# A change to a kernel

A Trainium2 kernel in raw Bass. Each change is traced through the code before it is run; then its result is given, and at the end why.

## The inputs

The reference program's inputs, by name, type and shape:

~~~text
L0_attn_x: float32 [8, 512, 256]
L0_attn_w_dq: float32 [192, 256]
L0_attn_w_uq: float32 [256, 192]
L0_attn_w_dkv: float32 [64, 256]
L0_attn_w_uk: float32 [256, 64]
L0_attn_w_uv: float32 [256, 64]
L0_attn_w_qr: float32 [1024, 192]
L0_attn_w_kr: float32 [1024, 256]
L0_attn_w_out: float32 [256, 256]
L0_ffn_gate_weight: float32 [32, 256]
L0_ffn_gate_up_proj: float32 [32, 192, 256]
L0_ffn_down_proj: float32 [32, 256, 96]
L0_ffn_merge_groups: int32 [32]
L0_ffn_dominant_experts: int32 [8]
L0_c: float32 [8, 256]
L0_wmod: float32 [256, 1536]
~~~

## The kernel

This version passes the check below. Parts that the changes do not touch are left out, as marked.

~~~python
from contextlib import ExitStack
import numpy as np
import concourse.bass as bass
from concourse import mybir
ALU = mybir.AluOpType
ACT = mybir.ActivationFunctionType
AX_X = mybir.AxisListType.X
F32 = mybir.dt.float32
F32R = mybir.dt.float32r
BF16 = mybir.dt.bfloat16
I32 = mybir.dt.int32
P = 128
B, S, E = 8, 512, 256
H, HD, RD = 16, 16, 64
HALF = RD // 2
CQ, CKV = 192, 64
HG = 4
NG = H // HG
DK = RD + HD
TT = S // P
EC = E // P
SCALE = float(1.0 / np.sqrt(DK))
EPS = 1e-5
NX, TOPK, G, FI = 32, 8, 8, 96
FT = G * FI // P
NROPE = 2 * P
NQ = NG * NROPE + H * HD
MASKED = -1.0e30
ST_TILES = []
# ... lines 30 to 33 left out
NTILE = len(ST_TILES)
PT_COLS = HG * 2 * P
PT_RING = 2
ST_JOBS = [(u, h, min(HG, 512 // t[2])) for u, t in enumerate(ST_TILES) for h in range(0, HG, min(HG, 512 // t[2]))]
NST = len(ST_JOBS)
MAX_JOBS = []
for _h in (0, 2):
    MAX_JOBS += [[(_h, 3)], [(_h, 0), (_h, 2)], [(_h + 1, 3)], [(_h + 1, 0), (_h + 1, 2)], [(_h, 1), (_h + 1, 1)]]
NMAX = len(MAX_JOBS)
MAX_FROM = 2
FULL_RING, PROB_RING, OT_BANKS = 4, 2, 2
INNER_RING = 4
HV = HD + 1
DOWN_PIECES = [[(a, min((a // P + 1) * P, (g + 1) * FI) - a)
                for a in sorted({g * FI, (((g + 1) * FI - 1) // P) * P}) if a >= g * FI] for g in range(G)]
FUSE = [(c, at, min(512, NQ - at)) for c in range(EC) for at in range(0, NQ, 512)]
def project_steps(ahead, g, between=()):
    out = [("rope", ahead, g, 0), ("rotate", ahead, g, 0), *between, ("rope", ahead, g, 1), ("rotate", ahead, g, 1)]
    return out + ([("content", ahead, g)] if g % 2 == 0 else [])
def attend_steps(g, maxima, between={}):
    out, at = [], 0
    for n in range(NST):
        out.append(("score", 0, g, n))
        u = ST_JOBS[n][0]
        if u > 0 and (n + 1 == NST or ST_JOBS[n + 1][0] > u):
            out.append(("value", 0, g, u - 1))
        if n >= MAX_FROM:
            take = len(maxima) * (n - MAX_FROM + 1) // (NST - 1 - MAX_FROM)
            out += maxima[at:take]
            at = take
        out += between.get(n, [])
    return out + [("value", 0, g, NTILE - 1)]
def all_maxima(ahead, g):
    return [("maxima", ahead, g, i) for i in range(NMAX)]
def setup_steps():
    out = [("stats1", 0), ("fuse", 0), ("norm1", 0)] + [("fuse", i) for i in range(1, len(FUSE))]
    out += [("silu",), ("mod",), ("split_keys",), ("turn1", 0, 0), ("turn1", 0, 1), ("gates",)]
    out += [("latent", 0)] + project_steps(0, 0) + [("heads", 0, 0), ("values", 0, 0), ("values", 0, 1)]
    out += project_steps(0, 1) + [("heads", 0, 1)]
    out += [("rope", 0, 2, 0), ("rotate", 0, 2, 0), ("spread",)]
    maxima = all_maxima(0, 0)
    for k in range(EC):
        out += maxima[5 * k:5 * k + 5] + [("split_ffn", k)]
    return out + [("rope", 0, 2, 1), ("shift", 0, 0), ("rotate", 0, 2, 1), ("content", 0, 2)]
def body_steps(last):
    def next_batch(*steps):
        return [] if last else list(steps)
    out = [("loads", 0)] + next_batch(("load_next", 1))
    out += attend_steps(0, all_maxima(0, 1), {6: next_batch(("stats1", 1))})
    out += [("shift", 0, 1), ("heads", 0, 2)] + project_steps(0, 3) + [("attn_out", 0, 0)]
    out += attend_steps(1, all_maxima(0, 2), {4: next_batch(("norm1", 1)),
                                              8: next_batch(("turn1", 1, 0), ("turn1", 1, 1))})
    out += [("shift", 0, 2), ("heads", 0, 3)]
    out += next_batch(("latent", 1), *project_steps(1, 0)) + [("attn_out", 0, 1)]
    out += attend_steps(2, all_maxima(0, 3)) + [("shift", 0, 3)] + next_batch(("heads", 1, 0))
    out += next_batch(*project_steps(1, 1)) + [("attn_out", 0, 2)]
    out += attend_steps(3, next_batch(*all_maxima(1, 0))) + next_batch(("shift", 1, 0), ("heads", 1, 1))
    out += [("attn_out", 0, 3)]
    out += next_batch(("values", 1, 0), ("values", 1, 1), ("rope", 1, 2, 0), ("rotate", 1, 2, 0))
    out += [("mix", 0, 0), ("mix", 0, 1), ("stats2", 0), ("norm2", 0)]
    out += next_batch(("content", 1, 2)) + [("turn2", 0, 0), ("turn2", 0, 1)]
    out += next_batch(("rope", 1, 2, 1), ("rotate", 1, 2, 1))
    out += [("logits", 0, 0), ("logits", 0, 1), ("top", 0)]
    out += [("gate", 0, 0), ("up", 0, 0), ("gate", 0, 1), ("up", 0, 1), ("turn_w", 0), ("gate", 0, 2), ("up", 0, 2)]
# ... lines 98 to 102 left out
def banks_of(step):
    kind = step[0]
    if kind in ("rope", "content"):
        return 2
    return int(kind in ("mod", "gates", "turn1", "turn2", "fuse", "latent", "values", "maxima", "shift",
                        "logits", "gate", "up", "turn_w", "weigh"))
def ring_places(steps):
    place, n = {}, 0
    for s in steps:
        for i in range(banks_of(s)):
            place[(*s, i) if banks_of(s) > 1 else s] = n
            n += 1
    return place, n
SETUP, FIRST, LAST = setup_steps(), body_steps(False), body_steps(True)
PLACES = {}
for _name, _steps in (("setup", SETUP), ("body", FIRST), ("last", LAST)):
    PLACES[_name] = ring_places(_steps)
NSETUP, NBODY = PLACES["setup"][1], PLACES["body"][1]
assert NBODY % FULL_RING == 0
class Count:
    def __init__(self, sem, per, by=1):
        self.sem, self.per, self.by = sem, per, by
    def at(self, b, ahead, k):
        return b * (self.per * self.by) + (ahead * self.per + k + 1) * self.by
def block_program(nc, x, wu_t, w_dq, wk_t, wdkv_t, wuk_t, wuv_t, wo_p, gw_t, gup_t, dn_t, groups, chosen,
                  c_t, wmod, cos_t, sin_t, out):
    gates_dram = nc.dram_tensor("gates_scratch", [B, 2 * E], F32, kind="Internal").ap()
    ctx = ExitStack()
    with ctx:
        def sb(name, shape, dt=F32):
            return ctx.enter_context(nc.sbuf_tensor(name, shape, dt))
        def sem(name):
            return ctx.enter_context(nc.semaphore(name))
        wq_hi, wq_lo = sb("wq_hi", [P, EC, NQ], F32R), sb("wq_lo", [P, EC, NQ], F32R)
        wk_hi, wk_lo = sb("wk_hi", [P, EC, NG * NROPE], F32R), sb("wk_lo", [P, EC, NG * NROPE], F32R)
        wd_hi, wd_lo = sb("wd_hi", [P, EC, CKV], F32R), sb("wd_lo", [P, EC, CKV], F32R)
        gu_hi, gu_lo = sb("gu_hi", [P, EC, 2 * G * FI], F32R), sb("gu_lo", [P, EC, 2 * G * FI], F32R)
        gw_hi, gw_lo = sb("gw_hi", [P, EC, NX], F32R), sb("gw_lo", [P, EC, NX], F32R)
        wuk, wuv = sb("wuk", [CKV, E]), sb("wuv", [CKV, E])
        wo = sb("wo", [P, NG, E])
        dn = sb("dn", [P, FT, E])
        spread = sb("spread", [2 * NX, G * FI], F32R)
        table = sb("table", [P, 2, S])
        modT = sb("modT", [P, 8, B])
        gate_bc = sb("gate_bc", [P, 2 * E])
        ident, ident_b = sb("ident", [P, P]), sb("ident_b", [P, P], BF16)
        mask_qk, mask_kq = sb("mask_qk", [P, P], BF16), sb("mask_kq", [P, P], BF16)
        half_neg = sb("half_neg", [P, TT])
        xn = sb("xn", [P, TT, E])
        xr = sb("xr", [P, TT, E])
        hf = xn[:, :, :].rearrange("p (c t) e -> p c (t e)", c=EC)
        h1_hi, h1_lo = sb("h1_hi", [P, EC, S], F32R), sb("h1_lo", [P, EC, S], F32R)
        ckv = sb("ckv", [CKV, S])
        vals = sb("vals", [P, TT, H * HV + 32 - HV])
        h2_hi, h2_lo = sb("h2_hi", [P, EC, S], F32R), sb("h2_lo", [P, EC, S], F32R)
        rot = sb("rot", [P, 2, 2, 4, S])
        con = sb("con", [P, 2, 2, S])
        qh = sb("qh", [P, 2, HG, S], F32R)
        kh = sb("kh", [P, 2, HG, S], F32R)
        pt = sb("pt", [P, PT_RING * PT_COLS])
        inner = pt[:, :].rearrange("p (k s) -> p k s", k=INNER_RING)
        on = sb("on", [P, NG, S])
        small = sb("small", [P, 128])
        sum2 = hf[:, 0, :].rearrange("p (t e) -> p t e", t=2)
        wT = sb("wT", [2 * NX, S], F32R)
        mcol = sb("mcol", [P, 2, HG * TT])
        nm = sb("nm", [HG * TT, 2, P])
        stat, mv = small[:, 0:24].rearrange("p (t k) -> p t k", t=TT), small[:, 24:32].rearrange("p (t k) -> p t k", t=TT)
        veps, rstd = small[:, 32:36], small[:, 36:40]
        lg = sb("lg", [P, TT, NX])
# ... lines 173 to 177 left out
        ct = sb("ct", [P, EC, B])
        gid = small[0:2 * NX, 100:101]
        idx_sb = sb("idx_sb", [1, G], I32)
        grp_i = sb("grp_i", [2 * NX, 1], I32)
        def flat(tile, dims="p a b s"):
            return tile.rearrange(f"{dims} -> {dims[0]} ({dims[2:]})")
        gu_st = [room[:, 0:2 * G * FI] for room in (pt[:, :], flat(on[:, :, :], "p g s"))]
        wk_st = [flat(xr[:, :, :], "p t e"), flat(con[:, :, :, :])[:, 0:NG * NROPE]]
        gnum = flat(con[:, :, :, :])[:, NG * NROPE:NG * NROPE + G * FI]
        rot_flat, at = flat(rot[:, :, :, :, :], "p a b k s"), [0]
        gates, gates_abs = (room[0:B, 2 * G * FI:2 * G * FI + 2 * E] for room in (pt[:, :], flat(on[:, :, :], "p g s")))
        def staged(chunks, n):
            at[0] += chunks * n
            return rot_flat[:, at[0] - chunks * n:at[0]].rearrange("p (c n) -> p c n", c=chunks)
        wu_st, wdq_st, wd_st, gw_st = staged(2, NQ), staged(2, E), staged(EC, CKV), staged(EC, NX)
        wmod_st = staged(EC, 6 * E)
        assert at[0] <= 2 * 2 * 4 * S
        full = [ctx.enter_context(nc.psum_tensor(f"full{i}", [P, 512], F32)) for i in range(FULL_RING)]
        prob = [ctx.enter_context(nc.psum_tensor(f"prob{i}", [P, 512], F32)) for i in range(PROB_RING)]
        ot = [ctx.enter_context(nc.psum_tensor(f"ot{i}", [P, 512], F32)) for i in range(OT_BANKS)]
        ld_x, ld_mod, ld_q, ld_k, ld_tab, ld_small, ld_ffn, ld_idx = (
            sem(n) for n in ("ld_x", "ld_mod", "ld_q", "ld_k", "ld_tab", "ld_small", "ld_ffn", "ld_idx"))
        x_loaded = Count(sem("x_loaded"), 1, 16)
# ... lines 201 to 204 left out
        NHD = 6
# ... lines 206 to 216 left out
        hi_ready = [Count(sem(f"h{i}_hi_ready"), EC) for i in (1, 2)]
        lo_ready = [Count(sem(f"h{i}_lo_ready"), EC) for i in (1, 2)]
        rotated = Count(sem("rotated"), 2 * NG)
        max_read = Count(sem("max_read"), NG * NMAX)
        sums_moved = Count(sem("sums_moved"), NG)
        sums_inverted = Count(sem("sums_inverted"), NG)
        attn_ready = Count(sem("attn_ready"), NG)
        mix_gated = Count(sem("mix_gated"), 2)
        mix_added = Count(sem("mix_added"), 2)
        logits_read = Count(sem("logits_read"), 2)
        row_max = Count(sem("row_max"), 1)
        logits_shifted = Count(sem("logits_shifted"), 1)
        top_found = Count(sem("top_found"), 1)
# ... lines 230 to 248 left out
        consts_ready, pool_setup = sem("consts_ready"), sem("pool_setup")
        turned = [Count(sem(f"h{i}_modulated"), EC) for i in (1, 2)]
        latent_ready = Count(sem("latent_ready"), 1)
        vals_ready = Count(sem("vals_ready"), 2)
# ... lines 253 to 260 left out
        def full_value(b, part, place):
            if part == "setup":
                return place + 1
            return b * NBODY + (NSETUP + place + 1)
        def bank(part, place):
            return full[(place if part == "setup" else NSETUP + place) % FULL_RING]
        def wait_full(e, b, part, step):
            place = PLACES[part][0][step]
            e.wait_ge(full_sem, full_value(b, part, place))
            return bank(part, place)
        def wait(e, count, b, ahead, k):
            v = count.at(b, ahead, k)
            if not isinstance(v, int) or v > 0:
                e.wait_ge(count.sem, v)
        def wait_alone(e, count, b, ahead, k):
            wait(e, count, b, ahead, k)
            e.sem_inc(waits_passed, 1)
# ... lines 278 to 294 left out
        ORDER = {part: sorted(PLACES[part][0], key=PLACES[part][0].get) for part in PLACES}
        SETUP_READ = {("mod",): (mod_read, 1), ("gates",): (gates_read, 1),
                      **{("fuse", i): (fuse_read, i + 1) for i in range(len(FUSE))}}
        def take_bank(e, b, part, step):
# ... lines 299 to 308 left out
            if prev is not None:
                if prev in SETUP_READ:
                    e.wait_ge(*SETUP_READ[prev])
                else:
                    count, ahead, k = reader(prev)
                    wait(e, count, b, ahead + shift, k)
            return bank(part, place)
        def parts(program):
            def run(e):
                program(e, 0, "setup", SETUP)
                program(e, 0, "body", FIRST)
                with e.Fori(1, B - 1) as b:
                    program(e, b, "body", FIRST)
                program(e, B - 1, "last", LAST)
            return run
        def head_value(b, ahead, g):
            ahead, g = ahead + g // NG, g % NG
            return g % 2, ahead, g // 2
        def wait_parity(e, counts, b, ahead, g):
            par, ahead, k = head_value(b, ahead, g)
            wait(e, counts[par], b, ahead, k)
        block = ctx.enter_context(nc.Block())
        @block.sync
        def _(sp):
            def x_rows(b, ahead):
                return x[bass.ds(b + ahead, 1), :, :].rearrange("o (t p) e -> p (o t) e", p=P)
# ... lines 335 to 348 left out
            sp.dma_start(wuk[:, :], wuk_t).then_inc(ld_small, 16)
            sp.dma_start(wuv[:, :], wuv_t).then_inc(ld_small, 16)
            sp.dma_start(wo[:, :, :], wo_p.rearrange("g p e -> p g e")).then_inc(ld_small, 16)
            sp.dma_start(grp_i[0:NX, :], groups).then_inc(ld_small, 16)
            sp.dma_start(grp_i[NX:2 * NX, :], groups).then_inc(ld_small, 16)
# ... lines 354 to 364 left out
            sp.wait_ge(gates_ready, 1)
            sp.dma_start(gates_dram, gates).then_inc(gates_stored, 16)
            sp.wait_ge(gates_stored, 16)
            sp.wait_ge(key_ones, 1)
            def program(sp, b, part, steps):
                for step in steps:
                    kind, ahead = step[0], step[1] if len(step) > 1 else 0
                    if kind == "heads":
                        g = step[2]
                        par = g % 2
                        wait_alone(sp, prob_filled, b, ahead, (g - 2) * NST + NST - 1)
                        for t, dst in ((0, kh), (1, qh)):
                            wait_alone(sp, rope_ready, b, ahead, 2 * g + t)
                            for half, slot in ((0, 0), (1, 2)):
                                sp.dma_start(dst[half * HALF:(half + 1) * HALF, par, :, :].bitcast(F32),
                                             rot[:, par, t, slot, :]).then_inc(heads_loaded[par].sem, 16)
                        row, pair = (g % 2) * HG * HD, g // 2
                        for t, dst in ((0, kh), (1, qh)):
                            wait_alone(sp, con_ready, b, ahead, 2 * pair + t)
                            sp.dma_start(dst[RD:DK, par, :, :].bitcast(F32), con[row:row + HG * HD, pair, t, :])\
                              .then_inc(heads_loaded[par].sem, 16)
                    elif kind == "shift":
                        g = step[2]
                        wait_alone(sp, nm_ready, b, ahead, g)
                        sp.dma_start(qh[DK:DK + 1, g % 2, :, :].bitcast(F32).rearrange("o h (q t) -> o h q t", q=TT),
                                     nm[:, g % 2, :]).then_inc(shift_loaded[g % 2].sem, 16)
                    elif kind == "loads":
                        wait_alone(sp, stored, b, ahead - 1, 0)
                        wait_alone(sp, down_gated, b, ahead - 1, 1)
                        sp.dma_start(xr[:, :, :], x_rows(b, ahead)).then_inc(res_loaded.sem, 16)
                        sp.dma_start(gate_bc[:, :], gates_dram[bass.ds(b + ahead, 1), :].broadcast_to([P, 2 * E]))\
                          .then_inc(gate_loaded.sem, 16)
                    elif kind == "load_next":
                        if isinstance(b, int) and b == 0:
                            wait_alone(sp, lo_ready[0], b, 0, 1)
                        else:
                            wait_alone(sp, lo_ready[1], b, -1, 1)
                        sp.dma_start(xn[:, :, :], x_rows(b, ahead)).then_inc(x_loaded.sem, 16)
                    elif kind == "store":
                        wait_alone(sp, down_added, b, ahead, 1)
                        sp.dma_start(out[bass.ds(b + ahead, 1), :, :].rearrange("o (t p) e -> p (o t) e", p=P),
                                     xr[:, :, :]).then_inc(stored.sem, 16)
            parts(program)(sp)
            sp.wait_ge(stored.sem, 16 * B)
        @block.gpsimd
        def _(pool):
            pool.memset(ident[:, :], 0.0).then_inc(pool_setup, 1)
            pool.memset(mask_qk[:, :], 0.0).then_inc(pool_setup, 1)
            pool.memset(mask_kq[:, :], 0.0).then_inc(pool_setup, 1)
            pool.memset(half_neg[:, :], -0.5)
            pool.memset(vals[:, :, :], 1.0)
            pool.wait_ge(pool_setup, 3)
            pool.affine_select(out=ident[:, :], in_=ident[:, :], compare_op=ALU.not_equal, fill=1.0, base=0,
                               pattern=[[-1, P]], channel_multiplier=1).then_inc(pool_setup, 1)
            pool.affine_select(out=mask_qk[:, :], in_=mask_qk[:, :], compare_op=ALU.is_ge, fill=MASKED, base=0,
                               pattern=[[-1, P]], channel_multiplier=1)
            pool.affine_select(out=mask_kq[:, :], in_=mask_kq[:, :], compare_op=ALU.is_ge, fill=MASKED, base=0,
                               pattern=[[1, P]], channel_multiplier=-1)
            pool.iota(gnum.rearrange("p (g i) -> p g i", g=G), pattern=[[1, G], [0, FI]], base=0,
                      channel_multiplier=0, allow_small_or_imprecise_dtypes=True).then_inc(pool_setup, 1)
            pool.wait_ge(pool_setup, 5)
            pool.tensor_copy(ident_b[:, :], ident[:, :]).then_inc(consts_ready, 1)
            def program(pool, b, part, steps):
                for step in steps:
                    kind, ahead = step[0], step[1] if len(step) > 1 else 0
                    if kind in ("norm1", "norm2"):
                        i = int(kind[-1]) - 1
                        wait(pool, var_ready[i], b, ahead, 0)
                        pool.tensor_tensor(rstd, veps, half_neg[:, :], ALU.pow).then_inc(rstd_ready[i].sem, 1)
                    elif kind == "rotate":
                        g, t = step[2:]
                        room = rot[:, g % 2, t, :, :]
                        wait(pool, rotated, b, ahead, 2 * g + t)
                        pool.tensor_tensor(room[:, 0, :], room[:, 0, :], room[:, 3, :], ALU.subtract)
                        pool.tensor_tensor(room[:, 2, :], room[:, 2, :], room[:, 1, :], ALU.add)\
                            .then_inc(rope_ready.sem, 1)
            parts(program)(pool)
        @block.scalar
        def _(sc):
            def program(sc, b, part, steps):
                for step in steps:
# ... lines 446 to 449 left out
                    elif kind == "split_keys":
                        sc.wait_ge(ld_k, 64)
                        sc.activation(wd_hi[:, :, :], wd_st, ACT.Copy).then_inc(keys_hi_ready, 1)
                        for k in range(EC):
                            sc.activation(wk_hi[:, k, :], wk_st[k], ACT.Copy).then_inc(keys_hi_ready, 1)
                        sc.activation(gw_hi[:, :, :], gw_st, ACT.Copy).then_inc(keys_hi_ready, 1)
                    elif kind == "fuse":
                        i = step[1]
                        ps = wait_full(sc, b, part, step)
                        ec, c0, n = FUSE[i]
                        sc.activation(wq_hi[:, ec, c0:c0 + n], ps[:, 0:n], ACT.Copy).then_inc(fuse_hi_ready, 1)
                    elif kind == "split_ffn":
                        k = step[1]
                        sc.wait_ge(ld_ffn, 16 * (EC * G + sum(map(len, DOWN_PIECES))))
                        sc.activation(gu_hi[:, k, :], gu_st[k], ACT.Copy).then_inc(ffn_hi_ready, 1)
                    elif kind == "loads" and part == "body" and isinstance(b, int):
                        sc.wait_ge(ffn_split, EC)
# ... lines 467 to 476 left out
                    elif kind == "latent":
                        wait(sc, vals_ready, b, ahead - 1, 1)
                        ps = wait_full(sc, b, part, step)
                        sc.activation(ckv[:, :], ps[0:CKV, :], ACT.Copy).then_inc(latent_ready.sem, 1)
                    elif kind == "values":
                        i = step[2]
                        wait(sc, value_added, b, ahead, -1)
                        if part == "setup" and i == 0:
                            sc.wait_ge(pool_setup, 4)
                        ps = wait_full(sc, b, part, step)
                        sc.activation(vals[:, 2 * i:2 * i + 2, 0:H * HV].rearrange("p t (h d) -> p t h d", h=H)[:, :, :, 0:HD],
                                      ps[:, :].rearrange("p (t h d) -> p t h d", t=2, h=H), ACT.Copy)\
                          .then_inc(vals_ready.sem, 1)
                    elif kind == "content":
                        g = step[2]
                        wait_parity(sc, heads_loaded, b, ahead - 1, g - 3 + NG)
                        if part == "setup" and g == 2:
                            sc.wait_ge(spread_ready, 1)
                        for t in range(2):
                            ps = wait_full(sc, b, part, (*step, t))
                            sc.activation(con[:, g // 2, t, :], ps[:, :], ACT.Copy).then_inc(con_ready.sem, 1)
                    elif kind == "shift":
                        g = step[2]
# ... lines 500 to 504 left out
                    elif kind == "score":
# ... lines 506 to 508 left out
                        at, cols = (u % PT_RING) * PT_COLS + h0 * w, nh * w
                        wait(sc, value_added, b, ahead, g * NTILE + u - PT_RING)
                        wait(sc, prob_filled, b, ahead, g * NST + n)
                        sc.activation(pt[:, at:at + cols], prob[(g * NST + n) % PROB_RING][:, 0:cols], ACT.Exp,
# ... lines 513 to 516 left out
                    elif kind == "turn_w":
                        ps = wait_full(sc, b, part, step)
                        sc.activation(wT[0:NX, :], ps[0:NX, :], ACT.Copy).then_inc(wT_hi_ready.sem, 1)
                    elif kind == "gate":
                        k = step[2]
# ... lines 522 to 527 left out
        def _(ve):
            chained = [0]
            def chain(instruction):
                chained[0] += 1
                instruction.then_inc(setup_chain, 1)
                ve.wait_ge(setup_chain, chained[0])
            ve.memset(kh[64:P, :, :, :].bitcast(F32), 1.0)
            ve.memset(qh[64:P, :, :, :].bitcast(F32), 0.0).then_inc(key_ones, 1)
            def program(ve, b, part, steps):
                for step in steps:
                    kind, ahead = step[0], step[1] if len(step) > 1 else 0
                    if kind == "silu":
                        ve.wait_ge(tanh_c_ready, 1)
                        chain(ve.scalar_tensor_tensor(scT[:, :, :], scT[:, :, :], 1.0, ct[:, :, :], ALU.add, ALU.mult))
                        ve.tensor_scalar(scT[:, :, :], scT[:, :, :], 0.5, None, ALU.mult).then_inc(silu_ready, 1)
                    elif kind == "split_keys":
                        ve.wait_ge(keys_hi_ready, 2 + EC)
# ... lines 545 to 556 left out
                    elif kind == "gates":
# ... lines 558 to 560 left out
                        ve.sem_inc(gates_read, 1)
                        chain(ve.scalar_tensor_tensor(gates_abs, gates_abs, -1.0, gates_abs,
                                                      ALU.mult, ALU.max))
                        chain(ve.tensor_scalar(gates_abs, gates_abs, 0.25, None, ALU.max))
                        ve.scalar_tensor_tensor(gates, gates, -1.0, gates_abs,
                                                ALU.add, ALU.mult).then_inc(gates_ready, 1)
                    elif kind == "spread":
                        ve.wait_ge(ld_small, 16 * 5)
                        ve.wait_ge(pool_setup, 5)
                        chain(ve.tensor_copy(gid, grp_i[:, :]))
                        ve.tensor_scalar(spread[:, :], gnum[0:2 * NX, :], gid, None, ALU.is_equal)\
                          .then_inc(spread_ready, 1)
                    elif kind == "fuse":
                        i = step[1]
                        ps = wait_full(ve, b, part, step)
# ... lines 576 to 579 left out
                    elif kind == "split_ffn":
                        k = step[1]
                        ve.wait_ge(ffn_hi_ready, k + 1)
                        ve.tensor_tensor(gu_lo[:, k, :], gu_st[k], gu_hi[:, k, :], ALU.subtract).then_inc(ffn_split, 1)
                    elif kind in ("stats1", "stats2"):
                        i = int(kind[-1]) - 1
# ... lines 586 to 594 left out
                        wait(ve, aggregated[i], b, ahead, 0)
                        ve.tensor_scalar(veps, mv[:, :, 1], EPS, None, ALU.add).then_inc(var_ready[i].sem, 1)
                    elif kind in ("norm1", "norm2"):
                        i = int(kind[-1]) - 1
# ... lines 599 to 612 left out
                    elif kind == "rotate":
# ... lines 614 to 617 left out
                        for half in range(2):
                            ps = wait_full(ve, b, part, ("rope", *step[1:], half))
                            last = ve.tensor_tensor(rot[:, g % 2, t, 2 * half:2 * half + 2, :],
                                                    ps[:, :].unsqueeze(1).broadcast_to([P, 2, S]), table[:, :, :],
                                                    ALU.mult)
                        last.then_inc(rotated.sem, 1)
                    elif kind == "maxima":
# ... lines 625 to 634 left out
                        else:
                            for h, q in pieces:
                                w = (q + 1) * P
                                last = ve.reduce_max(mcol[:, g % 2, h * TT + q:h * TT + q + 1], ps[:, at:at + w], AX_X)
                                at += w
                        last.then_inc(max_read.sem, 1)
                    elif kind == "attn_out":
                        g = step[2]
                        o = ot[g % OT_BANKS]
                        wait_alone(ve, value_added, b, ahead, g * NTILE + NTILE - 1)
                        ve.stream_shuffle(on[:, g, :], o[:, :], [HD] * 32).then_inc(sums_moved.sem, 1)
                        wait(ve, sums_moved, b, ahead, g)
                        ve.reciprocal(on[:, g, :], on[:, g, :]).then_inc(sums_inverted.sem, 1)
                        wait(ve, sums_inverted, b, ahead, g)
                        ve.tensor_tensor(on[:, g, :], o[:, :], on[:, g, :], ALU.mult).then_inc(attn_ready.sem, 1)
                    elif kind == "mix":
                        i = step[2]
                        if i == 0:
                            wait(ve, gate_loaded, b, ahead, 0)
                            wait(ve, res_loaded, b, ahead, 0)
                        wait(ve, mix_filled, b, ahead, i)
                        ps = ot[i]
                        gate = gate_bc[:, 0:E].unsqueeze(1).broadcast_to([P, 2, E])
                        ve.tensor_tensor(sum2[:, :, :], ps[:, :].rearrange("p (t e) -> p t e", t=2), gate, ALU.mult)\
# ... lines 659 to 672 left out
                    elif kind == "top":
# ... lines 674 to 687 left out
                        wait(ve, top_summed, b, ahead, 0)
                        ve.reciprocal(rden, den).then_inc(sum_inverted.sem, 1)
                        wait(ve, top_removed, b, ahead, 0)
                        ve.scalar_tensor_tensor(rest[:, :, :], rest[:, :, :], 0.0, ex[:, :, :], ALU.is_lt, ALU.mult)\
# ... lines 692 to 714 left out
                    elif kind == "weigh":
# ... lines 716 to 718 left out
                        room = inner[:, k % INNER_RING, :]
                        ve.tensor_tensor(room, room, ps[:, :], ALU.mult).then_inc(inner_ready.sem, 1)
                    elif kind == "join":
                        i = step[2]
# ... lines 723 to 733 left out
        def _(pe):
            def three(ps, whi, wlo, xhi, xlo, ready=lambda c: None):
                for c in range(EC):
                    ready(c)
                    pe.matmul(ps, wlo(c), xhi(c), start=c == 0, stop=False)
                    pe.matmul(ps, whi(c), xlo(c), start=False, stop=False)
                    last = pe.matmul(ps, whi(c), xhi(c), start=False, stop=c == EC - 1)
                return last
            def columns(hi, lo, c0, n):
                return (lambda c: hi[:, c, c0:c0 + n]), (lambda c: lo[:, c, c0:c0 + n])
            rows1 = (lambda c: h1_hi[:, c, :]), (lambda c: h1_lo[:, c, :])
            rows2 = (lambda c: h2_hi[:, c, :]), (lambda c: h2_lo[:, c, :])
            def program(pe, b, part, steps):
                for step in steps:
# ... lines 748 to 831 left out
                    elif kind == "shift":
                        g = step[2]
                        wait(pe, max_read, b, ahead, g * NMAX + NMAX - 1)
                        ps = take_bank(pe, b, part, step)
                        pe.transpose(ps[0:HG * TT, 0:P], mcol[:, g % 2, :], ident[:, :]).then_inc(full_sem, 1)
                    elif kind == "score":
                        g, n = step[2:]
# ... lines 839 to 845 left out
                        for i in range(nh):
# ... lines 847 to 849 left out
                            if diagonal:
                                last = pe.matmul(ps[:, at:at + P], ident_b[:, :], mask_kq[:, :],
                                                 start=False, stop=True)
                        last.then_inc(prob_sem, 1)
                    elif kind == "value":
                        g, u = step[2:]
                        if u == 0:
                            wait(pe, vals_ready, b, ahead, 1)
                            wait(pe, attn_ready, b, ahead, g - OT_BANKS)
                            if g < OT_BANKS:
                                wait(pe, down_gated, b, ahead - 1, g)
                        jobs = [n for n in range(NST) if ST_JOBS[n][0] == u]
                        wait(pe, exp_ready, b, ahead, g * NST + jobs[-1])
                        o = ot[g % OT_BANKS]
                        j, q0, w, _ = ST_TILES[u]
                        final = u == NTILE - 1 or ST_TILES[u + 1][0] == 0
                        for h in range(HG):
                            at, v0 = (u % PT_RING) * PT_COLS + h * w, (HG * g + h) * HV
                            last = pe.matmul(o[32 * h:32 * h + 32, q0:q0 + w], vals[:, j, v0:v0 + 32],
                                             pt[:, at:at + w], start=j == 0, stop=final)
                        last.then_inc(value_added.sem, 1)
                    elif kind == "mix":
                        i = step[2]
                        for t in range(2):
                            tok = (2 * i + t) * P
                            for g in range(NG):
                                if (i, t) == (0, 0):
                                    wait(pe, attn_ready, b, ahead, max(g, NG - OT_BANKS))
                                last = pe.matmul(ot[i][:, t * E:(t + 1) * E], on[:, g, tok:tok + P], wo[:, g, :],
                                                 start=g == 0, stop=g == NG - 1)
                        last.then_inc(mix_filled.sem, 1)
                    elif kind == "logits":
                        i = step[2]
                        ps = take_bank(pe, b, part, step)
                        for t in range(2):
                            tok = (2 * i + t) * P
                            last = three(ps[:, t * NX:(t + 1) * NX],
                                         lambda c: h2_hi[:, c, tok:tok + P], lambda c: h2_lo[:, c, tok:tok + P],
# ... lines 888 to 890 left out
                    elif kind in ("gate", "up"):
# ... lines 892 to 895 left out
                        at = (kind == "up") * G * FI + k * P
                        three(ps[:, :], *columns(gu_hi, gu_lo, at, P), *rows2).then_inc(full_sem, 1)
                    elif kind == "turn_w":
                        wait(pe, weights_ready, b, ahead, 0)
# ... lines 900 to 922 left out
_OUT = (B, S, E)
def kernel(L0_attn_x, L0_attn_w_dq, L0_attn_w_uq, L0_attn_w_dkv, L0_attn_w_uk, L0_attn_w_uv, L0_attn_w_qr,
# ... lines 925 to 928 left out
    def rope_rows(w):
        w = np.asarray(w)
        return w.reshape(NG, HG, 2, HALF, w.shape[1]).transpose(0, 2, 3, 1, 4).reshape(NG * NROPE, w.shape[1])
    def content_rows(w):
        w = np.asarray(w)
        return w.reshape(NG, HG, HD, w.shape[1]).transpose(0, 2, 1, 3).reshape(H * HD, w.shape[1])
    inv_freq = (1.0 / 10000.0 ** (np.arange(0, RD, 2, dtype=np.float32) / np.float32(RD))).astype(np.float32)
    angle = inv_freq[:, None] * np.arange(S, dtype=np.float32)[None, :]
    wo = np.asarray(L0_attn_w_out).T.reshape(NG, HG, HD, E)
    data = {
        "x": np.asarray(L0_attn_x),
        "wu_t": np.concatenate([rope_rows(L0_attn_w_qr), content_rows(L0_attn_w_uq)]).T,
        "w_dq": np.asarray(L0_attn_w_dq),
        "wk_t": rope_rows(L0_attn_w_kr).T,
        "wdkv_t": np.asarray(L0_attn_w_dkv).T,
        "wuk_t": content_rows(L0_attn_w_uk).T,
        "wuv_t": np.asarray(L0_attn_w_uv).T,
        "wo_p": np.concatenate([wo, np.zeros_like(wo)], axis=2).reshape(NG, P, E),
        "gw_t": np.asarray(L0_ffn_gate_weight).T,
        "gup_t": np.asarray(L0_ffn_gate_up_proj).transpose(0, 2, 1),
        "dn_t": np.asarray(L0_ffn_down_proj).transpose(0, 2, 1),
        "groups": np.asarray(L0_ffn_merge_groups).reshape(NX, 1),
        "chosen": np.asarray(L0_ffn_dominant_experts).reshape(1, G),
        "c_t": np.asarray(L0_c).T,
        "wmod": np.asarray(L0_wmod),
        "cos_t": np.repeat(np.cos(angle), HG, axis=0),
        "sin_t": np.repeat(np.sin(angle), HG, axis=0),
# ... lines 956 to 958 left out
    for name, a in data.items():
        a = np.ascontiguousarray(a)
        arrays[f"{name}_dram"] = a
        args.append(nc.dram_tensor(f"{name}_dram", a.shape, mybir.dt.from_np(a.dtype), kind="ExternalInput").ap())
    out = nc.dram_tensor("out_dram", _OUT, F32, kind="ExternalOutput").ap()
# ... lines 964 to 967 left out
~~~

## The check

Each version is built for the chip and then run in the instruction-level simulator with its race detector on. The run must end, and the outputs must be finite and agree with the reference within bounds. A version can fail by a data race, a semaphore race, a deadlock, NaN or inf, wrong values, a read of memory that it has not written, or a refusal by the build. The simulator fills memory that was never written with NaN and refuses most reads of bytes that still belong to an earlier tile.

## Change 1, to the kernel above

~~~diff
--- before.py
+++ after.py
@@ -43,12 +43,13 @@
 MAX_FROM = 2
 FULL_RING, PROB_RING, OT_BANKS = 4, 2, 2
 INNER_RING = 4
-HV = HD + 1
+HV = 2 * HD
+NPAIR = NG // 2
 DOWN_PIECES = [[(a, min((a // P + 1) * P, (g + 1) * FI) - a)
                 for a in sorted({g * FI, (((g + 1) * FI - 1) // P) * P}) if a >= g * FI] for g in range(G)]
 FUSE = [(c, at, min(512, NQ - at)) for c in range(EC) for at in range(0, NQ, 512)]
 def project_steps(ahead, g, between=()):
-    out = [("rope", ahead, g, 0), ("rotate", ahead, g, 0), *between, ("rope", ahead, g, 1), ("rotate", ahead, g, 1)]
+    out = [("rope", ahead, g, 0), *between, ("rotate", ahead, g, 0), ("rope", ahead, g, 1), ("rotate", ahead, g, 1)]
     return out + ([("content", ahead, g)] if g % 2 == 0 else [])
 def attend_steps(g, maxima, between={}):
     out, at = [], 0
@@ -62,7 +63,9 @@
             out += maxima[at:take]
             at = take
         out += between.get(n, [])
-    return out + [("value", 0, g, NTILE - 1)]
+    return out
+def last_value(g):
+    return [("value", 0, g, NTILE - 1)]
 def all_maxima(ahead, g):
     return [("maxima", ahead, g, i) for i in range(NMAX)]
 def setup_steps():
@@ -80,14 +83,14 @@
         return [] if last else list(steps)
     out = [("loads", 0)] + next_batch(("load_next", 1))
     out += attend_steps(0, all_maxima(0, 1), {6: next_batch(("stats1", 1))})
-    out += [("shift", 0, 1), ("heads", 0, 2)] + project_steps(0, 3) + [("attn_out", 0, 0)]
+    out += [("shift", 0, 1), ("heads", 0, 2)] + project_steps(0, 3, last_value(0)) + [("attn_out", 0, 0)]
     out += attend_steps(1, all_maxima(0, 2), {4: next_batch(("norm1", 1)),
                                               8: next_batch(("turn1", 1, 0), ("turn1", 1, 1))})
     out += [("shift", 0, 2), ("heads", 0, 3)]
-    out += next_batch(("latent", 1), *project_steps(1, 0)) + [("attn_out", 0, 1)]
+    out += next_batch(("latent", 1)) + last_value(1) + next_batch(*project_steps(1, 0)) + [("attn_out", 0, 1)]
     out += attend_steps(2, all_maxima(0, 3)) + [("shift", 0, 3)] + next_batch(("heads", 1, 0))
-    out += next_batch(*project_steps(1, 1)) + [("attn_out", 0, 2)]
-    out += attend_steps(3, next_batch(*all_maxima(1, 0))) + next_batch(("shift", 1, 0), ("heads", 1, 1))
+    out += next_batch(*project_steps(1, 1, last_value(2))) + ([] if not last else last_value(2)) + [("attn_out", 0, 2)]
+    out += attend_steps(3, next_batch(*all_maxima(1, 0))) + last_value(3) + next_batch(("shift", 1, 0), ("heads", 1, 1))
     out += [("attn_out", 0, 3)]
     out += next_batch(("values", 1, 0), ("values", 1, 1), ("rope", 1, 2, 0), ("rotate", 1, 2, 0))
     out += [("mix", 0, 0), ("mix", 0, 1), ("stats2", 0), ("norm2", 0)]
@@ -139,7 +142,7 @@
         gu_hi, gu_lo = sb("gu_hi", [P, EC, 2 * G * FI], F32R), sb("gu_lo", [P, EC, 2 * G * FI], F32R)
         gw_hi, gw_lo = sb("gw_hi", [P, EC, NX], F32R), sb("gw_lo", [P, EC, NX], F32R)
         wuk, wuv = sb("wuk", [CKV, E]), sb("wuv", [CKV, E])
-        wo = sb("wo", [P, NG, E])
+        wo = sb("wo", [P, NPAIR, E])
         dn = sb("dn", [P, FT, E])
         spread = sb("spread", [2 * NX, G * FI], F32R)
         table = sb("table", [P, 2, S])
@@ -153,7 +156,8 @@
         hf = xn[:, :, :].rearrange("p (c t) e -> p c (t e)", c=EC)
         h1_hi, h1_lo = sb("h1_hi", [P, EC, S], F32R), sb("h1_lo", [P, EC, S], F32R)
         ckv = sb("ckv", [CKV, S])
-        vals = sb("vals", [P, TT, H * HV + 32 - HV])
+        vals = sb("vals", [P, TT, 2, H // 2, HV])
+        keep = sb("keep", [P, 2])
         h2_hi, h2_lo = sb("h2_hi", [P, EC, S], F32R), sb("h2_lo", [P, EC, S], F32R)
         rot = sb("rot", [P, 2, 2, 4, S])
         con = sb("con", [P, 2, 2, S])
@@ -161,7 +165,8 @@
         kh = sb("kh", [P, 2, HG, S], F32R)
         pt = sb("pt", [P, PT_RING * PT_COLS])
         inner = pt[:, :].rearrange("p (k s) -> p k s", k=INNER_RING)
-        on = sb("on", [P, NG, S])
+        on_room = sb("on", [P, NPAIR + 1, S])
+        on, norm = on_room[:, 0:NPAIR, :], on_room[:, NPAIR, :]
         small = sb("small", [P, 128])
         sum2 = hf[:, 0, :].rearrange("p (t e) -> p t e", t=2)
         wT = sb("wT", [2 * NX, S], F32R)
@@ -181,16 +186,16 @@
         grp_i = sb("grp_i", [2 * NX, 1], I32)
         def flat(tile, dims="p a b s"):
             return tile.rearrange(f"{dims} -> {dims[0]} ({dims[2:]})")
-        gu_st = [room[:, 0:2 * G * FI] for room in (pt[:, :], flat(on[:, :, :], "p g s"))]
+        gu_st = [room[:, 0:2 * G * FI] for room in (pt[:, :], flat(on_room[:, :, :], "p g s"))]
         wk_st = [flat(xr[:, :, :], "p t e"), flat(con[:, :, :, :])[:, 0:NG * NROPE]]
         gnum = flat(con[:, :, :, :])[:, NG * NROPE:NG * NROPE + G * FI]
         rot_flat, at = flat(rot[:, :, :, :, :], "p a b k s"), [0]
-        gates, gates_abs = (room[0:B, 2 * G * FI:2 * G * FI + 2 * E] for room in (pt[:, :], flat(on[:, :, :], "p g s")))
         def staged(chunks, n):
             at[0] += chunks * n
             return rot_flat[:, at[0] - chunks * n:at[0]].rearrange("p (c n) -> p c n", c=chunks)
         wu_st, wdq_st, wd_st, gw_st = staged(2, NQ), staged(2, E), staged(EC, CKV), staged(EC, NX)
         wmod_st = staged(EC, 6 * E)
+        gates, gates_abs = pt[0:B, 2 * G * FI:2 * G * FI + 2 * E], staged(1, 2 * E)[0:B, 0, :]
         assert at[0] <= 2 * 2 * 4 * S
         full = [ctx.enter_context(nc.psum_tensor(f"full{i}", [P, 512], F32)) for i in range(FULL_RING)]
         prob = [ctx.enter_context(nc.psum_tensor(f"prob{i}", [P, 512], F32)) for i in range(PROB_RING)]
@@ -220,7 +225,8 @@
         max_read = Count(sem("max_read"), NG * NMAX)
         sums_moved = Count(sem("sums_moved"), NG)
         sums_inverted = Count(sem("sums_inverted"), NG)
-        attn_ready = Count(sem("attn_ready"), NG)
+        normalised = Count(sem("normalised"), NG)
+        pair_ready = Count(sem("pair_ready"), NPAIR)
         mix_gated = Count(sem("mix_gated"), 2)
         mix_added = Count(sem("mix_added"), 2)
         logits_read = Count(sem("logits_read"), 2)
@@ -412,8 +418,10 @@
             pool.memset(mask_qk[:, :], 0.0).then_inc(pool_setup, 1)
             pool.memset(mask_kq[:, :], 0.0).then_inc(pool_setup, 1)
             pool.memset(half_neg[:, :], -0.5)
-            pool.memset(vals[:, :, :], 1.0)
-            pool.wait_ge(pool_setup, 3)
+            pool.memset(vals[:, :, :, :, :], 0.0).then_inc(pool_setup, 1)
+            pool.wait_ge(pool_setup, 4)
+            pool.memset(vals[:, :, 0, :, HD:HD + 1], 1.0)
+            pool.memset(vals[:, :, 1, :, 0:1], 1.0)
             pool.affine_select(out=ident[:, :], in_=ident[:, :], compare_op=ALU.not_equal, fill=1.0, base=0,
                                pattern=[[-1, P]], channel_multiplier=1).then_inc(pool_setup, 1)
             pool.affine_select(out=mask_qk[:, :], in_=mask_qk[:, :], compare_op=ALU.is_ge, fill=MASKED, base=0,
@@ -422,7 +430,7 @@
                                pattern=[[1, P]], channel_multiplier=-1)
             pool.iota(gnum.rearrange("p (g i) -> p g i", g=G), pattern=[[1, G], [0, FI]], base=0,
                       channel_multiplier=0, allow_small_or_imprecise_dtypes=True).then_inc(pool_setup, 1)
-            pool.wait_ge(pool_setup, 5)
+            pool.wait_ge(pool_setup, 6)
             pool.tensor_copy(ident_b[:, :], ident[:, :]).then_inc(consts_ready, 1)
             def program(pool, b, part, steps):
                 for step in steps:
@@ -482,11 +490,13 @@
                         i = step[2]
                         wait(sc, value_added, b, ahead, -1)
                         if part == "setup" and i == 0:
-                            sc.wait_ge(pool_setup, 4)
+                            sc.wait_ge(pool_setup, 5)
                         ps = wait_full(sc, b, part, step)
-                        sc.activation(vals[:, 2 * i:2 * i + 2, 0:H * HV].rearrange("p t (h d) -> p t h d", h=H)[:, :, :, 0:HD],
-                                      ps[:, :].rearrange("p (t h d) -> p t h d", t=2, h=H), ACT.Copy)\
-                          .then_inc(vals_ready.sem, 1)
+                        for parity in range(2):
+                            last = sc.activation(vals[:, 2 * i:2 * i + 2, parity, :, parity * HD:(parity + 1) * HD],
+                                                 ps[:, :].rearrange("p (t a k d) -> p t a k d", t=2, a=2, d=HD)
+                                                 [:, :, parity, :, :], ACT.Copy)
+                        last.then_inc(vals_ready.sem, 1)
                     elif kind == "content":
                         g = step[2]
                         wait_parity(sc, heads_loaded, b, ahead - 1, g - 3 + NG)
@@ -531,6 +541,11 @@
                 chained[0] += 1
                 instruction.then_inc(setup_chain, 1)
                 ve.wait_ge(setup_chain, chained[0])
+            for parity in range(2):
+                chain(ve.memset(keep[:, parity:parity + 1], float(parity)))
+                for q in range(0, P, HV):
+                    last = ve.memset(keep[q:q + HD, parity:parity + 1], 1.0 - parity)
+            chain(last)
             ve.memset(kh[64:P, :, :, :].bitcast(F32), 1.0)
             ve.memset(qh[64:P, :, :, :].bitcast(F32), 0.0).then_inc(key_ones, 1)
             def program(ve, b, part, steps):
@@ -566,7 +581,7 @@
                                                 ALU.add, ALU.mult).then_inc(gates_ready, 1)
                     elif kind == "spread":
                         ve.wait_ge(ld_small, 16 * 5)
-                        ve.wait_ge(pool_setup, 5)
+                        ve.wait_ge(pool_setup, 6)
                         chain(ve.tensor_copy(gid, grp_i[:, :]))
                         ve.tensor_scalar(spread[:, :], gnum[0:2 * NX, :], gid, None, ALU.is_equal)\
                           .then_inc(spread_ready, 1)
@@ -642,11 +657,21 @@
                         g = step[2]
                         o = ot[g % OT_BANKS]
                         wait_alone(ve, value_added, b, ahead, g * NTILE + NTILE - 1)
-                        ve.stream_shuffle(on[:, g, :], o[:, :], [HD] * 32).then_inc(sums_moved.sem, 1)
+                        if g % 2:
+                            wait_alone(ve, normalised, b, ahead, g - 1)
+                        else:
+                            wait_alone(ve, pair_ready, b, ahead, g // 2 - 1)
+                        ve.stream_shuffle(norm, o[:, :], [(1 - g % 2) * HD] * 32).then_inc(sums_moved.sem, 1)
                         wait(ve, sums_moved, b, ahead, g)
-                        ve.reciprocal(on[:, g, :], on[:, g, :]).then_inc(sums_inverted.sem, 1)
+                        ve.reciprocal(norm, norm).then_inc(sums_inverted.sem, 1)
                         wait(ve, sums_inverted, b, ahead, g)
-                        ve.tensor_tensor(on[:, g, :], o[:, :], on[:, g, :], ALU.mult).then_inc(attn_ready.sem, 1)
+                        dst = norm if g % 2 else on[:, g // 2, :]
+                        ve.scalar_tensor_tensor(dst, o[:, :], keep[:, g % 2:g % 2 + 1], norm, ALU.mult, ALU.mult)\
+                          .then_inc(normalised.sem, 1)
+                        if g % 2:
+                            wait(ve, normalised, b, ahead, g)
+                            ve.tensor_tensor(on[:, g // 2, :], on[:, g // 2, :], norm, ALU.add)\
+                              .then_inc(pair_ready.sem, 1)
                     elif kind == "mix":
                         i = step[2]
                         if i == 0:
@@ -855,7 +880,7 @@
                         g, u = step[2:]
                         if u == 0:
                             wait(pe, vals_ready, b, ahead, 1)
-                            wait(pe, attn_ready, b, ahead, g - OT_BANKS)
+                            wait(pe, normalised, b, ahead, g - OT_BANKS)
                             if g < OT_BANKS:
                                 wait(pe, down_gated, b, ahead - 1, g)
                         jobs = [n for n in range(NST) if ST_JOBS[n][0] == u]
@@ -864,19 +889,21 @@
                         j, q0, w, _ = ST_TILES[u]
                         final = u == NTILE - 1 or ST_TILES[u + 1][0] == 0
                         for h in range(HG):
-                            at, v0 = (u % PT_RING) * PT_COLS + h * w, (HG * g + h) * HV
-                            last = pe.matmul(o[32 * h:32 * h + 32, q0:q0 + w], vals[:, j, v0:v0 + 32],
+                            at, k = (u % PT_RING) * PT_COLS + h * w, (g // 2) * HG + h
+                            last = pe.matmul(o[HV * h:HV * (h + 1), q0:q0 + w], vals[:, j, g % 2, k, :],
                                              pt[:, at:at + w], start=j == 0, stop=final)
                         last.then_inc(value_added.sem, 1)
                     elif kind == "mix":
                         i = step[2]
                         for t in range(2):
                             tok = (2 * i + t) * P
-                            for g in range(NG):
+                            for pair in range(NPAIR):
+                                if (i, t, pair) == (0, 0, 0):
+                                    wait(pe, normalised, b, ahead, NG - OT_BANKS)
                                 if (i, t) == (0, 0):
-                                    wait(pe, attn_ready, b, ahead, max(g, NG - OT_BANKS))
-                                last = pe.matmul(ot[i][:, t * E:(t + 1) * E], on[:, g, tok:tok + P], wo[:, g, :],
-                                                 start=g == 0, stop=g == NG - 1)
+                                    wait(pe, pair_ready, b, ahead, pair)
+                                last = pe.matmul(ot[i][:, t * E:(t + 1) * E], on[:, pair, tok:tok + P], wo[:, pair, :],
+                                                 start=pair == 0, stop=pair == NPAIR - 1)
                         last.then_inc(mix_filled.sem, 1)
                     elif kind == "logits":
                         i = step[2]
@@ -934,7 +961,8 @@
         return w.reshape(NG, HG, HD, w.shape[1]).transpose(0, 2, 1, 3).reshape(H * HD, w.shape[1])
     inv_freq = (1.0 / 10000.0 ** (np.arange(0, RD, 2, dtype=np.float32) / np.float32(RD))).astype(np.float32)
     angle = inv_freq[:, None] * np.arange(S, dtype=np.float32)[None, :]
-    wo = np.asarray(L0_attn_w_out).T.reshape(NG, HG, HD, E)
+    wo = np.asarray(L0_attn_w_out).T.reshape(NPAIR, 2, HG, HD, E).transpose(0, 2, 1, 3, 4)
+    wuv = np.asarray(L0_attn_w_uv).reshape(NPAIR, 2, HG, HD, CKV).transpose(1, 0, 2, 3, 4)
     data = {
         "x": np.asarray(L0_attn_x),
         "wu_t": np.concatenate([rope_rows(L0_attn_w_qr), content_rows(L0_attn_w_uq)]).T,
@@ -942,8 +970,8 @@
         "wk_t": rope_rows(L0_attn_w_kr).T,
         "wdkv_t": np.asarray(L0_attn_w_dkv).T,
         "wuk_t": content_rows(L0_attn_w_uk).T,
-        "wuv_t": np.asarray(L0_attn_w_uv).T,
-        "wo_p": np.concatenate([wo, np.zeros_like(wo)], axis=2).reshape(NG, P, E),
+        "wuv_t": wuv.reshape(H * HD, CKV).T,
+        "wo_p": wo.reshape(NPAIR, P, E),
         "gw_t": np.asarray(L0_ffn_gate_weight).T,
         "gup_t": np.asarray(L0_ffn_gate_up_proj).transpose(0, 2, 1),
         "dn_t": np.asarray(L0_ffn_down_proj).transpose(0, 2, 1),
~~~

### Trace

1. The diff, hunk by hunk.
- Constants: `HV` goes from 17 to 32 and `NPAIR = 2` is new. `project_steps` puts `between` after the first rope.
- `attend_steps` drops the last value step. `last_value(g)` is placed by `body_steps`.
- `wo` becomes [P, 2, 256], `vals` [P, 4, 2, 8, 32], `keep` [P, 2] is new, and `on_room` [P, 3, 512] splits into `on` and `norm`.
- `gu_st[1]` lies in `on_room`, and `gates_abs` moves into the staging room of `rot`.
- Semaphores: `attn_ready` becomes `normalised` (4 per batch) and `pair_ready` (2 per batch).
- Pool: `vals` is zeroed with an increment, then two ones memsets follow. The `pool_setup` waits become 4, 6, 5 and 6.
- ScalarE `values` becomes two activations. VectorE fills `keep`, and `attn_out` is rewritten.
- PE: value operands and waits, and mix over pairs. Host: `wuv_t` and `wo_p` are reordered.

2. Step lists. Is every last value issued exactly once? g=0 goes in through `project_steps(0, 3, last_value(0))`, in both FIRST and LAST. g=1 is always present. g=2 is inside `next_batch(...)` when not last, and comes from `([] if not last else last_value(2))` when last. g=3 is always present. Each precedes its `attn_out`, so `value_added` still gains NG*NTILE per batch. The value step uses no full bank and the rope, latent and content order is unchanged, so ring places and `NBODY` do not move.

3. Can the later value close a cycle? For g=0, PE runs shift, rope(3,0) with two banks, the value, then rope(3,1). The value waits for `exp_ready` of the last jobs. Those exps wait for `value_added` at `u - PT_RING`, a tile two back and already issued inside `attend_steps`. VectorE meets `attn_out` only after both rotates of group 3, and PE issues both ropes without needing `attn_out`. In g=1, u=1, ScalarE waits for tile NTILE-1 of g=0, which PE has issued before that attend. For g=1, latent comes before the value; its ScalarE reader waits for `vals_ready` of the earlier batch. For g=2 the value sits between rope(1,1,0) and rope(1,1,1), as for g=0. The bodies of `reader` and `take_bank` are partly left out, but the sequence of bank users has not changed. No cycle appears.

4. Space. `vals` grows from 4*287*4 = 4592 to 8192 bytes (+3600), `keep` adds 8, `wo` loses 2048 and `on` loses 2048. The net is -488 bytes per partition, so there is no new pressure.

5. Aliases. `gu_st[1]` takes 2*8*96 = 1536 columns and `on_room` has exactly 3*512 = 1536. The staged totals are 2560, 3072, 3200, 3264, 6336, then 6848 with `gates_abs`, under the 8192 of the assert. Columns 6336 to 6847 fall in `rot[:, 1, 1, 0:2]`. Does another owner touch them while the gates are computed? The first owner in `rot` is VectorE's rotate (0,1,1), which follows `("gates",)` and waits for PE's rope banks; before filling them PE has waited in `take_bank` for `rotated` of an earlier rotate, which VectorE raises after the gates; the Pool rotate and SP heads come after that through `rotated` and `rope_ready`. The gate chain waits for each write before the next read. The lines that first fill `gates_abs` (558 to 560) are left out. `norm` overlays staged columns read by ScalarE and VectorE in split_ffn; VectorE waited there for `ffn_hi_ready`, so its later shuffle into `norm` is ordered.

6. Pool counts. Increments are ident 1, mask_qk 2, mask_kq 3, vals 4. `pool.wait_ge(pool_setup, 4)` orders the zeroing before the ones and the ident memset before its select. The ident select makes 5 and iota makes 6. ScalarE waits for 5. Does that cover the ones memsets, which carry no increment? Each Q7 core handles its instructions in sequence, and the Trainium skill's GPSIMD page has completion require all eight cores with writes drained, so 5 follows both ones memsets. The spread step and `ident_b` wait for 6. The whole-tile memset has four free dimensions; the skill's SBUF page describes an operand as a start address with a 4-D tensor layout plus a channel count, so it fits. The ones memsets need two real free dimensions.

7. `vals` contents. For i=0 and parity 0, the output is [P, 2, 8, 16] at columns 0:16; for parity 1 it is at columns 16:32. The source splits 512 into t=2, a=2, k=8, d=16 and slices to the same shape, with three free dimensions on each side. The ones sit at column 16 (parity 0) and column 0 (parity 1), outside what is overwritten; the rest stays 0. The host order of `wuv` is (a, pair, h, d), so k = pair*4 + h, and PE reads `k = (g // 2) * HG + h`. For g=3, h=3 this is k=7, parity 1, head 15. It agrees. The increment rides on the second activation; ScalarE is strict FIFO.

8. `keep`. Column 0: all 0.0, then rows 0:16, 32:48, 64:80 and 96:112 become 1.0. Column 1 is the complement. The full-column memset is waited on by `chain` before the partial ones, and `chain(last)` waits for the final one; VectorE is strict FIFO too. Start partitions are multiples of 32. `chained[0]` counts on with later calls, so setup values stay consistent on this engine.

9. `attn_out`. For g=0, the shuffle source row is 16, the parity 0 sum. For g=1 it is row 0, the parity 1 sum. Could a reciprocal divide by zero? The source row is the softmax sum over exps in both cases. `scalar_tensor_tensor` has one PSUM tensor, one SBUF tensor and a [P, 1] scalar, all starting at partition 0, which respects the limit of one PSUM tensor input. At g=1, dst and in1 are both `norm` at the same addresses, element for element. Read after write: `sums_moved`, `sums_inverted`, and `normalised` at g before the add are all waited on. `on[:, 0, :]` from g=0 is covered by the wait on `normalised` g-1. Overwriting `norm` at g=2 waits for `pair_ready` at k=0, value 2b+1. At b=0, g=0 the value is 0, so `wait` emits nothing and only the `waits_passed` increment runs.

10. PSUM reuse. `normalised` at g comes from the last reader of `ot[g % 2]`; the add does not read it. PE value g=2 waits for 4b+1, g=3 for 4b+2. In the next batch, g=0 needs 4b'-1 plus `down_gated`. Mix into `ot[0]` waits for `normalised` k=2 (4b+3), the last user of that bank, then `pair_ready` 0 and 1. `pair_ready` 1 follows `normalised` 3, so `ot[1]` is free at i=1. The write to `on[:, 0, :]` in the next batch follows VectorE's own waits for `mix_filled`, after PE's reads. Value outputs still cover 32 partitions per head and one quadrant each, with the same start flags.

11. Projection. `wo` becomes (pair, h, a, d, E): row 32h + 16a + d. For pair 1, h=2, a=1, d=5 this is row 85; in `o` for g=3, head h=2 starts at 64 and the parity 1 value d=5 is at 64+16+5 = 85. It agrees. The cleared halves of each product are finite zeros, since `vals` is zero outside values and ones, so the sum in `on` is exact. The DMA "g p e -> p g e" matches [P, 2, 256].

12. Weighing. No fault was found in order, counts, layout or space. The riskiest new access is the reuse of `norm` across groups; it closes at `wait_alone(ve, pair_ready, b, ahead, g // 2 - 1)` and `wait_alone(ve, normalised, b, ahead, g - 1)`. What remains is unseen waiters on `pool_setup` or `setup_chain`. The forecast is a pass.

Verdict before the run: it passes the check (chance of passing: 87 in 100).

### Result

The version passed the check.

## Why change 1 passed

A near version failed with a data race:

~~~text
RaceCondition: Single-core race (core 0)
WRITE(on) without proper synchronization with prior op READ(on) which is DVE instruction #1276, but this WRITE is only synchronized with DVE instructions through #1275.
Prior Instruction I-2685 : DVE TensorScalarPtr wait:S[sums_inverted]>=31 out=[dt.float32@on_set+512:[[1536, 128], [1, 512]]] in=[dt.float32@ot0_set:[[512, 128], [1, 512]], dt.float32@keep_set:[[2, 128], [1, 1]], dt.float32@on_set+1024:[[1536, 128], [1, 512]]] op0=AluOpType.mult reverse0=False op1=AluOpType.mult reverse1=False apply_transpose=False is_tensor_scalar_addr=False is_scalar_tensor_tensor=True is_tensor_tensor_scan=False negate_second_output=False  update:S[normalised]++1
[cut]
~~~

From that version to this one:

~~~diff
--- before.py
+++ after.py
@@ -658,4 +658,8 @@
                         o = ot[g % OT_BANKS]
                         wait_alone(ve, value_added, b, ahead, g * NTILE + NTILE - 1)
+                        if g % 2:
+                            wait_alone(ve, normalised, b, ahead, g - 1)
+                        else:
+                            wait_alone(ve, pair_ready, b, ahead, g // 2 - 1)
                         ve.stream_shuffle(norm, o[:, :], [(1 - g % 2) * HD] * 32).then_inc(sums_moved.sem, 1)
                         wait(ve, sums_moved, b, ahead, g)
~~~

The easiest place to break is `norm`, one buffer that every group of `attn_out` now shares. In group g it is read by `ve.scalar_tensor_tensor(dst, o[:, :], keep[:, g % 2:g % 2 + 1], norm, ...)`. The next group's `ve.stream_shuffle(norm, ...)` then overwrites it.

The near version lacks the waits before the shuffle, and its message names I-2685, a read of `on_set+1024`, which is `norm`. The output `on_set+512` is `on[:, 1, :]`, so g = 2. The wait `sums_inverted>=31` is 7*4 + 2 + 1, so this is batch 7. The unordered write is likely the shuffle of g = 3. VectorE is synchronised only through #1275, likely the reciprocal, whose `sums_inverted` it had awaited.

The value wait does not help. PE's value step for g = 3 waits for `normalised` of g = 1, and `LAST` has no maxima in the fourth attend.

In this version `wait_alone(ve, normalised, b, ahead, g - 1)` waits for 31 at that point, exactly the count I-2685 raises. For even g, `wait_alone(ve, pair_ready, b, ahead, g // 2 - 1)` covers the add that read `norm`; that half alone is not run.

The rule comes from the message: the checker wants an awaited completion, or an explicit drain, between a VectorE instruction's read and a later VectorE overwrite of the same bytes, even though both are on one engine. The pass does not settle how a chip would behave without the waits.

The trace in hindsight. The forecast was right. Step 9 decided it, and step 12 named the two waits that the near version lacks. Step 5 is incomplete: "VectorE waited there for `ffn_hi_ready`, so its later shuffle into `norm` is ordered" covers ScalarE's read only. VectorE's own read of `gu_st[1]` is covered through `sc.wait_ge(ffn_split, EC)`, then `exp_ready` and `value_added`. Steps 3 and 5 touched left-out lines (`reader`, `take_bank`, the lines that first fill `gates_abs`); the pass settles those doubts for the checker, and likewise the unseen `pool_setup` and `setup_chain` waiters of step 12.

To carry over. When per-group slices are replaced by one scratch buffer shared by all groups, check that the engine awaits the last read of the scratch before the next group's first write to it, also when both are on VectorE, and check the last batch, where other steps drop out.
